# A change to a kernel

A Trainium2 kernel in Tile for eight cores. Each change is traced through the code before it is run; then its result is given, and at the end why.

## The reference

~~~python
import numpy as np
import jax
import jax.numpy as jnp
def _softmax(x, axis=-1):
    return jax.nn.softmax(x, axis=axis)
def _gelu(x):
    return jax.nn.gelu(x, approximate=True)
def _silu(x):
    return jax.nn.silu(x)
def _sigmoid(x):
    return jax.nn.sigmoid(x)
def _layernorm(x, axis=-1, eps=1e-05):
    m = jnp.mean(x, axis=axis, keepdims=True)
    v = jnp.var(x, axis=axis, keepdims=True)
    return (x - m) / jnp.sqrt(v + eps)
def _scatter_add(tgt, idx, src, axis=0):
    return tgt.at[idx].add(src)
def _segment_sum(src, seg, n):
    return jax.ops.segment_sum(src, seg, n)
kernel_name = 'mk_seq_preln_d1_jaxref_r8_780300'
def setup_float32(seed: int=0):
    np.random.seed(seed)
    _w = jnp.asarray
    def _L0_attn_setup():
        import jax, jax.numpy as jnp
        import numpy as np
        NUM_HEADS = 16
        def _l2_normalize_complex(z):
            n = jnp.sqrt(jnp.sum(jnp.abs(z) ** 2, axis=-1, keepdims=True))
            return z / n
        key = jax.random.key(0)
        k1, k2, k3, k4 = jax.random.split(key, 4)
        B, S, D = (4, 512, 256)
        scale = 1.0 / np.sqrt(D)
        return {'x': jax.random.normal(k1, (B, S, D), dtype=jnp.float32), 'W_q': jax.random.normal(k2, (D, D), dtype=jnp.float32) * scale, 'W_kv': jax.random.normal(k3, (D, D), dtype=jnp.float32) * scale, 'W_o': jax.random.normal(k4, (D, D), dtype=jnp.float32) * scale}
    _L0_attn_in = _L0_attn_setup()
    def _L0_ffn_setup():
        import jax, jax.numpy as jnp
        import numpy as np
        B_, S, D = (2, 256, 256)
        F_ = 1024
        R = 16
        H = 16
        HD = D // H
        MOD_SCALE = 0.1
        EPS = 1e-06
        def _rmsnorm(x, w):
            v = jnp.mean(x * x, axis=-1, keepdims=True)
            return x * jax.lax.rsqrt(v + EPS) * w
        def _attention(x, Wq, Wk, Wv, Wo):
            b, s, d = x.shape
            q = (x @ Wq.T).reshape(b, s, H, HD)
            k = (x @ Wk.T).reshape(b, s, H, HD)
            v = (x @ Wv.T).reshape(b, s, H, HD)
            scores = jnp.einsum('bqhd,bkhd->bhqk', q, k) / np.sqrt(HD).astype(np.float32)
            causal = jnp.tril(jnp.ones((s, s), bool))
            scores = jnp.where(causal, scores, jnp.finfo(scores.dtype).min)
            probs = jax.nn.softmax(scores, axis=-1)
            out = jnp.einsum('bhqk,bkhd->bqhd', probs, v).reshape(b, s, d)
            return out @ Wo.T
        key = jax.random.key(0)
        ks = jax.random.split(key, 12)
        sd = 0.02
        return {'hidden_states': jax.random.normal(ks[0], (B_, S, D), jnp.float32), 'ln1_w': jnp.ones((D,), jnp.float32), 'ln2_w': jnp.ones((D,), jnp.float32), 'Wq': jax.random.normal(ks[1], (D, D), jnp.float32) * sd, 'Wk': jax.random.normal(ks[2], (D, D), jnp.float32) * sd, 'Wv': jax.random.normal(ks[3], (D, D), jnp.float32) * sd, 'Wo': jax.random.normal(ks[4], (D, D), jnp.float32) * sd, 'A': jax.random.normal(ks[5], (D, R), jnp.float32) * (0.01 / np.sqrt(D)), 'B': jax.random.normal(ks[6], (R, F_), jnp.float32) * (0.01 / np.sqrt(R)), 'W_in_base': jax.random.normal(ks[7], (F_, D), jnp.float32) * sd, 'W_up_base': jax.random.normal(ks[8], (F_, D), jnp.float32) * sd, 'W_down': jax.random.normal(ks[9], (D, F_), jnp.float32) * sd}
    _L0_ffn_in = _L0_ffn_setup()
    _d = {'L0_attn_x': _L0_attn_in['x'], 'L0_attn_W_q': _L0_attn_in['W_q'], 'L0_attn_W_kv': _L0_attn_in['W_kv'], 'L0_attn_W_o': _L0_attn_in['W_o'], 'L0_ffn_ln1_w': _L0_ffn_in['ln1_w'], 'L0_ffn_ln2_w': _L0_ffn_in['ln2_w'], 'L0_ffn_Wq': _L0_ffn_in['Wq'], 'L0_ffn_Wk': _L0_ffn_in['Wk'], 'L0_ffn_Wv': _L0_ffn_in['Wv'], 'L0_ffn_Wo': _L0_ffn_in['Wo'], 'L0_ffn_A': _L0_ffn_in['A'], 'L0_ffn_B': _L0_ffn_in['B'], 'L0_ffn_W_in_base': _L0_ffn_in['W_in_base'], 'L0_ffn_W_up_base': _L0_ffn_in['W_up_base'], 'L0_ffn_W_down': _L0_ffn_in['W_down']}
    _x0 = _d['L0_attn_x']
    _d['L0_attn_x'] = jax.random.normal(jax.random.fold_in(jax.random.key(0), 1), (1, 1024, 256), dtype=_x0.dtype)
    del _x0
    return _d
def reference_float32(L0_attn_x, L0_attn_W_q, L0_attn_W_kv, L0_attn_W_o, L0_ffn_ln1_w, L0_ffn_ln2_w, L0_ffn_Wq, L0_ffn_Wk, L0_ffn_Wv, L0_ffn_Wo, L0_ffn_A, L0_ffn_B, L0_ffn_W_in_base, L0_ffn_W_up_base, L0_ffn_W_down):
    def _L0_attn_ref(x, W_q, W_kv, W_o):
        import jax, jax.numpy as jnp
        import numpy as np
        NUM_HEADS = 16
        def _l2_normalize_complex(z):
            n = jnp.sqrt(jnp.sum(jnp.abs(z) ** 2, axis=-1, keepdims=True))
            return z / n
        B, S, D = x.shape
        H = NUM_HEADS
        hd = D // H
        q = (x @ W_q.T).reshape(B, S, H, hd)
        kv = (x @ W_kv.T).reshape(B, S, H, hd)
        qf = jnp.fft.fft(q, axis=-1)
        kvf = jnp.fft.fft(kv, axis=-1)
        qf = _l2_normalize_complex(qf)
        kvf = _l2_normalize_complex(kvf)
        kvf = jnp.cumsum(kvf, axis=1)
        qv = qf * kvf
        values_hat = jnp.fft.ifft(qv, axis=-1).real.astype(x.dtype)
        values_hat = values_hat.reshape(B, S, D)
        return values_hat @ W_o.T
    def _L0_ffn_ref(hidden_states, ln1_w, ln2_w, Wq, Wk, Wv, Wo, A, B, W_in_base, W_up_base, W_down):
        import jax, jax.numpy as jnp
        import numpy as np
        B_, S, D = (2, 256, 256)
        F_ = 1024
        R = 16
        H = 16
        HD = D // H
        MOD_SCALE = 0.1
        EPS = 1e-06
        def _rmsnorm(x, w):
            v = jnp.mean(x * x, axis=-1, keepdims=True)
            return x * jax.lax.rsqrt(v + EPS) * w
        def _attention(x, Wq, Wk, Wv, Wo):
            b, s, d = x.shape
            q = (x @ Wq.T).reshape(b, s, H, HD)
            k = (x @ Wk.T).reshape(b, s, H, HD)
            v = (x @ Wv.T).reshape(b, s, H, HD)
            scores = jnp.einsum('bqhd,bkhd->bhqk', q, k) / np.sqrt(HD).astype(np.float32)
            causal = jnp.tril(jnp.ones((s, s), bool))
            scores = jnp.where(causal, scores, jnp.finfo(scores.dtype).min)
            probs = jax.nn.softmax(scores, axis=-1)
            out = jnp.einsum('bhqk,bkhd->bqhd', probs, v).reshape(b, s, d)
            return out @ Wo.T
        residual = hidden_states
        x = _rmsnorm(hidden_states, ln1_w)
        attn = _attention(x, Wq, Wk, Wv, Wo)
        mod = MOD_SCALE * jnp.tanh(attn @ A)
        h = _rmsnorm(residual, ln2_w)
        gate_pre = h @ W_in_base.T + mod * (h @ A) @ B
        gate = jax.nn.silu(gate_pre)
        up = h @ W_up_base.T
        mlp_out = gate * up @ W_down.T
        return residual + mlp_out
    x = L0_attn_x
    x = x + _L0_attn_ref(_layernorm(x, axis=-1), L0_attn_W_q, L0_attn_W_kv, L0_attn_W_o)
    x = x + _L0_ffn_ref(_layernorm(x, axis=-1), L0_ffn_ln1_w, L0_ffn_ln2_w, L0_ffn_Wq, L0_ffn_Wk, L0_ffn_Wv, L0_ffn_Wo, L0_ffn_A, L0_ffn_B, L0_ffn_W_in_base, L0_ffn_W_up_base, L0_ffn_W_down)
    return x
_drawn_inputs = setup_float32
def setup_float32(seed=0):
    import zlib
    import numpy as np
    out = dict(_drawn_inputs(seed))
    spreads = {'L0_ffn_ln1_w': (1.0, 0.6), 'L0_ffn_ln2_w': (1.0, 0.6)}
    factors = {'L0_ffn_Wq': 64.0,
     'L0_ffn_Wk': 64.0,
     'L0_ffn_Wv': 64.0,
     'L0_ffn_Wo': 64.0,
     'L0_ffn_A': 64.0,
     'L0_ffn_B': 64.0,
     'L0_ffn_W_in_base': 3.098,
     'L0_ffn_W_up_base': 3.048,
     'L0_ffn_W_down': 3.063}
    for name, (base, spread) in spreads.items():
        noise = np.random.default_rng([zlib.crc32(name.encode()), seed]).standard_normal(out[name].shape)
        drawn = base * np.exp(spread * noise) if base else spread * noise
        out[name] = jnp.asarray(drawn.astype(out[name].dtype))
    for name, factor in factors.items():
        out[name] = (out[name] * factor).astype(out[name].dtype)
    return out
def setup_inputs():
    return {k: jnp.asarray(v).astype(jnp.bfloat16) for k, v in setup_float32(0).items()}
def reference(**inputs):
    out = reference_float32(**{k: v.astype(jnp.float32) for k, v in inputs.items()})
    return jax.tree.map(lambda v: v.astype(jnp.bfloat16), out)
~~~

## The kernel

This version passes the check below.

~~~python
import numpy as np
import ml_dtypes
from concourse import mybir
import concourse.bass as bass
from concourse.replica_groups import CoreAddress, get_dma_mask_from_physical, logical_to_physical_core_id
AF = mybir.ActivationFunctionType
AL = mybir.AluOpType
AX = mybir.AxisListType
BF = mybir.dt.bfloat16
F32 = mybir.dt.float32
EN = mybir.EngineType
NEG = -1.0e30
ONES2 = 1.0019378662109375
ALL8 = ("core_a", "core_b", "hbm")
PLAN = '''
N00*4 N01*3 N00 N01 N00 N01*2 N11 R00 N11 R01 N11*2 R11 N10*4 M01 M00 R10 N20 E00a N20 S010*3 N20 S010 N20 S010*3
M11 R20 X010 S000*2 N21 S000*5 E11a N21*3 X000 M10 R21 S111*3 E10a S111*3 N31 S101*2 X111 S101 N31 S101*3 N31*2 P00
P01 R31 X101 M20 N30 S110*4 E20a N30*3 X110 S201 S211 S201 S211 S201 S211 R30 S201 S211 S201 S211 N40 X201 N40*2
S210 N40 S210*3 X211 P11 R40 M30 X210 S100 N41 S100*3 E30a S200 N41 S200 N41*2 S200 X100 S200 N50 S310 R41 S310*3
N50*2 N51 X200 S301 N51*2 S301*3 P10 R50 X310 M40 N60 S311*4 E40a N60*2 X301 N61 S300*3 N61 S300 N61 X311 P21 R60
X300 P20 M50 S411 S400 S411 S400 S411 S400 E50a S400 S410*2 X411 S410*2 P30 X400 M60 S401 S510 S401 S510 S401 X410
S510 E60d S510 S500 S510*2 S500*5 S600 S610 X401 S600 S610 S600 S610 X500 S600 S610 S600 S610 P31 P41 P40 H00 U10 n0
G00a U11 X600 T10 P51 T11 V10a P50 P61 P60 T00 W10a n1 T01 U00 W00d U01 V00d
'''.split()
def input_shard_spec():
    return {"L0_attn_x": (None, ALL8, None)}
def _constants():
    j = np.arange(8)
    d = np.arange(16)
    c = np.cos(2 * np.pi * np.outer(d, j) / 16)
    s = np.sin(2 * np.pi * np.outer(d, j) / 16)
    alt = (-1.0) ** d
    dre, dim = c / 4.0, -s / 4.0
    dim[:, 0] = alt / 4.0
    ga1, ga2, gb = c / 8.0, -c / 8.0, -s / 8.0
    ga1[:, 0] = 1.0 / 16
    ga2[:, 0] = alt / 16
    gb[:, 0] = 0.0
    e8 = np.eye(8)
    dft = np.concatenate([np.kron(e8, dre), np.kron(e8, dim)], 1)
    inv = np.concatenate([np.kron(e8, ga1), np.kron(e8, ga2), np.kron(e8, gb)], 1)
    w = np.array([1.0] + [2.0] * 7)
    ss = np.kron(np.eye(16), np.outer(w, np.ones(8)))
    ident = np.eye(128)
    i = np.arange(128)
    mask = np.where(i[None, :] <= i[:, None], 0.0, NEG)
    def halves(m):
        h = m.reshape(2, 64, 128).transpose(1, 0, 2).reshape(64, 256)
        return np.concatenate([h, h], 0)
    idh, mkh = halves(ident), halves(mask)
    for p in (63, 127):
        idh[p, 128:192], idh[p, 192:256] = 1.0, 0.0
        mkh[p, 192:256] = NEG
    bdm = (i[:, None] // 16 == np.arange(8)[None, :]).astype(float)
    crit = np.concatenate([dft, ident, ss], 1)
    rest = np.concatenate([inv, idh, mkh, bdm], 1)
    cen = np.concatenate([np.eye(256) - 1.0 / 256, np.full((256, 1), 1.0 / 256)], 1)
    sgn = np.concatenate([np.full((256,), -1.0), [1.0]])
    cen = np.concatenate([cen[:128], cen[128:], np.broadcast_to(sgn, (128, 257))], 1)
    before = (np.arange(8)[None, :] < np.arange(8)[:, None]).astype(np.float32)
    before = np.ascontiguousarray(np.broadcast_to(before[:, None, :], (8, 128, 8)))
    return crit.astype(ml_dtypes.bfloat16), rest.astype(ml_dtypes.bfloat16), cen.astype(ml_dtypes.bfloat16), before
def kernel(tc, ins, outs):
    nc = tc.nc
    out = outs[0]
    crit_np, rest_np, cen_np, before_np = _constants()
    crit_d = nc.inline_tensor(crit_np, name="c_crit")
    rest_d = nc.inline_tensor(rest_np, name="c_rest")
    cen_d = nc.inline_tensor(cen_np, name="c_cen")
    before_d = nc.inline_tensor(before_np, name="c_before")
    groups = [list(range(8))]
    mm = nc.tensor.matmul
    with tc.sbuf_pool(name="sb", bufs=1) as sb, tc.psum_pool(name="ps", bufs=1) as ps:
        uid = [0]
        def psum(tag, shape, dt=F32):
            uid[0] += 1
            return ps.tile(shape, dt, name=f"{tag}{uid[0]}", tag=tag, bufs={"nat": 2, "st": 3, "o": 1}[tag])
        def act(o, i, func, **kw):
            nc.scalar.activation(out=o, in_=i, func=func, **kw)
        def evac(eng, o, i):
            if eng == "a":
                act(o, i, AF.Copy)
            else:
                nc.vector.tensor_copy(out=o, in_=i)
        def sbt(name, shape, dt=BF):
            return sb.tile(shape, dt, name=name)
        x_sb = sbt("x_sb", [128, 256])
        crit = sbt("crit", [128, 384])
        rest = sbt("rest", [128, 712])
        cen = sbt("cen", [128, 771])
        wq1 = sbt("wq1", [128, 2, 256])
        wkv1 = sbt("wkv1", [128, 2, 256])
        wo1 = sbt("wo1", [128, 2, 256])
        before = sbt("before", [128, 8], F32)
        lnw = sbt("lnw", [128, 4])
        lnf = sbt("lnf", [128, 4], F32)
        wqk = sbt("wqk", [128, 4, 256])
        wv = sbt("wv", [128, 2, 256])
        woa = sbt("woa", [128, 2, 256])
        amat = sbt("amat", [128, 2, 16])
        bmat = sbt("bmat", [16, 1024])
        win = sbt("win", [128, 8, 256])
        wup = sbt("wup", [128, 8, 256])
        wdn = sbt("wdn", [128, 2, 1024])
        tot_all = sbt("tot_all", [128, 8, 2], F32)
        qk = sbt("qk", [128, 2, 8, 128])
        vall = sbt("vall", [128, 8, 34])
        mod_all = sbt("mod_all", [128, 8, 16])
        out_all = sbt("out_all", [128, 8, 256])
        wz = sbt("wz", [128, 128])
        eps = sbt("eps", [128, 2], F32)
        ones = sbt("ones", [128, 128], F32)
        mxt = [sbt(f"mxt{i}", [128, 3, 128]) for i in range(3)]
        dft, ident, ssw = crit[:, 0:128], crit[:, 128:256], crit[:, 256:384]
        inv = rest[:, 0:192]
        idh = rest[:, 192:448].rearrange("p (a b) -> p a b", a=2)
        mkh = rest[:, 448:704].rearrange("p (a b) -> p a b", a=2)
        bdm = rest[:, 704:712]
        order = tc.manual_schedule(engines={EN.PE, EN.Activation, EN.DVE, EN.Pool, EN.SP})
        coll = tc.collective(
            replica_groups=groups,
            shared_outs=[tot_all[:], qk[:], vall[:], mod_all[:], out_all[:]],
            sems=7,
        )
        with order:
            nc.scalar.preload_act_table_set("natural_log_exp_and_others")
            nc.sync.dma_start(out=x_sb[:], in_=ins["L0_attn_x"][0, :, :])
            nc.sync.dma_start(out=crit[:], in_=crit_d[:, :])
            nc.sync.dma_start(out=wkv1[:], in_=ins["L0_attn_W_kv"][:, :].rearrange("(b p) i -> p b i", p=128))
            nc.sync.dma_start(out=wq1[:], in_=ins["L0_attn_W_q"][:, :].rearrange("(b p) i -> p b i", p=128))
            nc.sync.dma_start(out=wo1[:], in_=ins["L0_attn_W_o"][:, :].rearrange("(b p) i -> p b i", p=128))
            nc.sync.dma_start(out=cen[:], in_=cen_d[:, :])
            nc.sync.dma_start(out=rest[:], in_=rest_d[:, :])
            nc.vector.memset(wz[:].bitcast(F32), 0.0)
            nc.vector.memset(eps[:, 0:1], 1e-5)
            nc.vector.memset(eps[:, 1:2], 1e-11)
            nc.vector.memset(qk[:, 0].rearrange("p a b -> p (a b)").bitcast(F32), 0.0)
            nc.gpsimd.memset(qk[:, 1].rearrange("p a b -> p (a b)").bitcast(F32), ONES2)
            nc.gpsimd.memset(vall[:].rearrange("p a b -> p (a b)").bitcast(F32), ONES2)
            for t in mxt:
                nc.gpsimd.memset(t[:].rearrange("p a b -> p (a b)").bitcast(F32), 0.0)
            nc.vector.memset(ones[:], 1.0)
            for n, key in enumerate(("L0_ffn_Wq", "L0_ffn_Wk")):
                nc.sync.dma_start(out=wqk[:, 2 * n:2 * n + 2, :], in_=ins[key][:, :].rearrange("(b p) i -> p b i", p=128))
            nc.sync.dma_start(out=wv[:], in_=ins["L0_ffn_Wv"][:, :].rearrange("(b p) i -> p b i", p=128))
            nc.sync.dma_start(out=woa[:], in_=ins["L0_ffn_Wo"][:, :].rearrange("(b p) i -> p b i", p=128))
            pid = nc.sync.partition_id()
            nc.sync.dma_start(out=before[:], in_=before_d[bass.ds(pid, 1), :, :].rearrange("a p r -> (a p) r"))
            src = ins["L0_ffn_W_in_base"][:, :].rearrange("(b p) i -> p b i", p=128)
            for h in range(2):
                nc.sync.dma_start(out=win[:, 2 * h:2 * h + 2, :], in_=src[:, 2 * h:2 * h + 2, :])
            nc.gpsimd.dma_start(out=amat[:], in_=ins["L0_ffn_A"][:, :].rearrange("(b p) i -> p b i", p=128))
            with nc.allow_non_contiguous_dma(reason="small strided parameter loads"):
                nc.gpsimd.dma_start(out=lnw[:, 0:2], in_=ins["L0_ffn_ln1_w"][:].rearrange("(b p) -> p b", p=128))
                nc.gpsimd.dma_start(out=lnw[:, 2:4], in_=ins["L0_ffn_ln2_w"][:].rearrange("(b p) -> p b", p=128))
        with coll as cc, tc.manual_schedule(engines={EN.PE, EN.Activation, EN.DVE, EN.Pool, EN.SP}):
            st6 = sbt("st6", [128, 6], F32)
            mv = sbt("mv", [128, 2], F32)
            rs = sbt("rs", [128, 1], F32)
            xl = sbt("xl", [128, 256])
            nc.vector.bn_stats(out=st6[:], in_=x_sb[:])
            nc.vector.bn_aggr(out=mv[:], in_=st6[:])
            act(rs[:], mv[:, 1:2], AF.Ln, bias=eps[:, 0:1])
            act(rs[:], rs[:], AF.Exp, scale=-0.5)
            nc.vector.tensor_scalar(out=xl[:], in0=x_sb[:], scalar1=mv[:, 0:1], scalar2=rs[:], op0=AL.subtract, op1=AL.mult)
            dmean = sbt("dmean", [128, 2, 128])
            nc.gpsimd.tensor_scalar(out=dmean[:, 0], in0=ident, scalar1=mv[:, 0:1], scalar2=None, op0=AL.mult)
            dm32 = sbt("dm32", [128, 128], F32)
            nc.gpsimd.tensor_scalar(out=dm32[:], in0=ident, scalar1=mv[:, 0:1], scalar2=None, op0=AL.mult)
            nc.gpsimd.tensor_tensor(out=dmean[:, 1], in0=dm32[:], in1=dmean[:, 0], op=AL.subtract)
            wf = sbt("wf", [128, 2, 2, 2, 128])
            xt = sbt("xt", [128, 2, 128])
            ob = psum("o", [128, 512])
            def warm(n, dst=None):
                d = psum("st", [128, 128])[:] if dst is None else dst
                for _ in range(n):
                    mm(d, lhsT=wz[:], rhs=wz[:], start=True, stop=True)
            def fold(n, w):
                for ib in range(2):
                    p = psum("st", [128, 2, 128])
                    for o in range(2):
                        mm(p[:, :, 64 * o:64 * o + 64], lhsT=w[:, o, ib * 128:(ib + 1) * 128],
                           rhs=dft.rearrange("p (c f) -> p c f", c=2), start=True, stop=True)
                    evac("ad"[ib], wf[:, n, ib], p[:])
            def spectra(n):
                p = psum("nat", [128, 2, 128])[:]
                for c in range(2):
                    for ib in range(2):
                        mm(p[:, c, :], lhsT=wf[:, n, ib, c, :], rhs=xt[:, ib, :], start=ib == 0, stop=ib == 1)
                sq = sbt(f"sq{n}", [128, 2, 128])
                act(sq[:], p, AF.Square)
                return p, sq
            def norms(n, sq):
                s_p = psum("st", [128, 128])
                for c in range(2):
                    mm(s_p[:], lhsT=ssw, rhs=sq[:, c], start=c == 0, stop=c == 1)
                r = sbt(f"rn{n}", [128, 128], F32)
                act(r[:], s_p[:], AF.Ln)
                act(r[:], r[:], AF.Exp, scale=-0.5)
                return r
            warm(22)
            fold(0, wkv1)
            xt_p = psum("nat", [128, 2, 128], BF)
            for b in range(2):
                nc.tensor.transpose(xt_p[:, b, :], xl[:, b * 128:(b + 1) * 128], ident)
            nc.vector.tensor_copy(out=xt[:], in_=xt_p[:])
            fold(1, wq1)
            spk, sqk = spectra(0)
            spq, sqq = spectra(1)
            wot = sbt("wot", [128, 2, 257])
            def wotr(vb):
                p = psum("st", [128, 257])
                for o in range(2):
                    mm(p[:], lhsT=wo1[:, o, vb * 128:(vb + 1) * 128], rhs=cen[:, 257 * o:257 * o + 257], start=o == 0, stop=o == 1)
                nc.vector.tensor_copy(out=wot[:, vb], in_=p[:])
            wotr(0)
            rk = norms(0, sqk)
            wotr(1)
            wof = sbt("wof", [128, 3, 257])
            def wofold(m):
                p = psum("st", [128, 257])
                for vb in range(2):
                    mm(p[64 * vb:64 * vb + 64, :], lhsT=inv[:, 64 * m:64 * m + 64], rhs=wot[:, vb, :], start=True, stop=True)
                return p
            rq = norms(1, sqq)
            kn = sbt("kn", [128, 2, 128], F32)
            tot = sbt("tot", [128, 2], F32)
            for c in range(2):
                nc.vector.tensor_tensor_reduce(out=kn[:, c, :], in0=spk[:, c, :], in1=rk[:], scale=1.0, scalar=0.0,
                                               op0=AL.mult, op1=AL.add, accum_out=tot[:, c:c + 1])
            cc.remote_dma_broadcast_einops(tot_all[:], tot[:], remote_sem=cc.sems[0], repeat="R p c -> S p R c")
            cc.wait_inc(cc.sems[0], 16, acquire=[tot_all[:]])
            nc.gpsimd.tensor_copy(out=lnf[:], in_=lnw[:])
            nc.gpsimd.dma_start(out=bmat[:], in_=ins["L0_ffn_B"][:, :])
            nc.vector.memset(win[0:1, 4, 0:1], 0.0)
            src = ins["L0_ffn_W_in_base"][:, :].rearrange("(b p) i -> p b i", p=128)
            for h in range(2, 4):
                nc.sync.dma_start(out=win[:, 2 * h:2 * h + 2, :], in_=src[:, 2 * h:2 * h + 2, :])
            src = ins["L0_ffn_W_up_base"][:, :].rearrange("(b p) i -> p b i", p=128)
            for h in range(4):
                nc.sync.dma_start(out=wup[:, 2 * h:2 * h + 2, :], in_=src[:, 2 * h:2 * h + 2, :])
            src = ins["L0_ffn_W_down"][:, :].rearrange("(b p) i -> p b i", p=128)
            for b in range(2):
                for h in range(2):
                    nc.sync.dma_start(out=wdn[:, b, 512 * h:512 * h + 512], in_=src[:, b, 512 * h:512 * h + 512])
            w0 = wofold(0)
            act(wof[:, 0], w0[:], AF.Copy)
            w1 = wofold(1)
            act(wof[:, 1], w1[:], AF.Copy)
            w2 = wofold(2)
            act(wof[:, 2], w2[:], AF.Copy)
            x1_p = ob[:, 0:257]
            for z in range(2):
                mm(x1_p, lhsT=dmean[:, z], rhs=cen[:, 514:771], start=z == 0, stop=False)
            mm(x1_p[:, 0:256], lhsT=ident, rhs=x_sb[:], start=False, stop=False)
            qn = sbt("qn", [128, 2, 128], F32)
            kc = sbt("kc", [128, 2, 128], F32)
            def scan(c):
                nc.vector.tensor_tensor_scan(out=kc[:, c, :], data0=ones[:], data1=kn[:, c, :], initial=0.0, op0=AL.mult, op1=AL.add)
            scan(0)
            nc.vector.tensor_tensor(out=qn[:], in0=spq, in1=rq[:, None, :].to_broadcast([128, 2, 128]), op=AL.mult)
            scan(1)
            m_p = psum("st", [128, 2, 16])
            for vb in range(2):
                for o in range(2):
                    mm(m_p[:, vb, :], lhsT=woa[:, o, vb * 128:(vb + 1) * 128], rhs=amat[:, o, :], start=o == 0, stop=o == 1)
            m_sb = sbt("m_sb", [128, 2, 16])
            act(m_sb[:], m_p[:], AF.Copy)
            bd = sbt("bd", [128, 2, 8, 16])
            for vb in range(2):
                nc.gpsimd.tensor_tensor(out=bd[:, vb], in0=m_sb[:, vb:vb + 1, :].to_broadcast([128, 8, 16]),
                                        in1=bdm[:, :, None].to_broadcast([128, 8, 16]), op=AL.mult)
            wqkt = sbt("wqkt", [128, 2, 2, 2, 128])
            for n in range(2):
                tp = psum("st", [128, 2, 256], BF)
                for ib in range(2):
                    for vb in range(2):
                        nc.tensor.transpose(tp[:, ib, vb * 128:(vb + 1) * 128], wqk[:, 2 * n + vb, ib * 128:(ib + 1) * 128], ident)
                for ib in range(2):
                    evac("a", wqkt[:, n, ib].rearrange("p b (s d) -> p b s d", s=8), tp[:, ib].rearrange("p (s b d) -> p b s d", s=8, b=2))
            wint = sbt("wint", [128, 2, 1024])
            wupt = sbt("wupt", [128, 2, 1024])
            wdnt = sbt("wdnt", [128, 8, 256])
            def wtr(dst, src, ib, hf, eng, tag="st", at=0):
                tp = psum(tag, [128, 4, 128], BF) if isinstance(tag, str) else tag[:, 4 * at:4 * at + 4]
                for f in range(4):
                    nc.tensor.transpose(tp[:, f, :], src[:, 4 * hf + f, ib * 128:(ib + 1) * 128], ident)
                pair = dst[:, ib, 512 * hf:512 * hf + 512].rearrange("p (f c) -> p f c", f=4), tp[:, 0:4]
                if eng:
                    evac(eng, *pair)
                return pair
            w10 = wtr(wint, win, 1, 0, None)
            pm = sbt("pm", [128, 2, 8], F32)
            pref = sbt("pref", [128, 2], F32)
            for c in range(2):
                nc.vector.tensor_tensor_reduce(out=pm[:, c, :], in0=tot_all[:, :, c], in1=before[:], scale=1.0, scalar=0.0,
                                               op0=AL.mult, op1=AL.add, accum_out=pref[:, c:c + 1])
            pr = sbt("pr", [128, 2, 2, 128])
            for c in range(2):
                nc.vector.scalar_tensor_tensor(out=pr[:, c], in0=kc[:, c:c + 1, :].to_broadcast([128, 2, 128]), scalar=pref[:, c:c + 1],
                                               in1=qn[:], op0=AL.add, op1=AL.mult)
            evac("d", *w10)
            terms = [(0, 0, 0), (0, 1, 2), (1, 0, 2), (1, 1, 1)]
            for n, (kcix, qix, m) in enumerate(terms):
                mm(x1_p, lhsT=pr[:, kcix, qix, :], rhs=wof[:, m, :], start=False, stop=n == 3)
            rs2 = sbt("rs2", [128, 3], F32)
            junk = sbt("junk", [128, 256])
            act(junk[:], x1_p[:, 0:256], AF.Square, accum_out=rs2[:, 2:3])
            act(rs2[:, 0:1], rs2[:, 2:3], AF.Ln, scale=(1.0 + 1e-6) / 256, bias=eps[:, 1:2])
            act(rs2[:, 0:1], rs2[:, 0:1], AF.Exp, scale=-0.5)
            wtr(wint, win, 0, 0, "d")
            wvt_p = psum("st", [128, 2, 256])
            for ib in range(2):
                for vb in range(2):
                    mm(wvt_p[:, ib, vb * 128:(vb + 1) * 128], lhsT=wv[:, vb, ib * 128:(ib + 1) * 128],
                       rhs=bd[:, vb].rearrange("p h c -> p (h c)"), start=True, stop=True)
            wvt = sbt("wvt", [128, 2, 256])
            act(wvt[:], wvt_p[:], AF.Copy)
            wtr(wint, win, 0, 1, "a")
            tw = psum("nat", [128, 8, 128], BF)
            wa = [wtr(wint, win, 1, 1, None, tw, 0), wtr(wupt, wup, 0, 0, None, tw, 1)]
            for w in wa:
                evac("a", *w)
            u = sbt("u", [128, 256])
            ut1 = sbt("ut1", [128, 2, 128])
            ut2 = sbt("ut2", [128, 2, 128])
            ut_p = []
            for b in range(2):
                sl = slice(b * 128, (b + 1) * 128)
                nc.vector.tensor_scalar(out=u[:, sl], in0=x1_p[:, sl], scalar1=rs2[:, 0:1], scalar2=None, op0=AL.mult)
                ut_p.append(psum("st", [128, 128], BF))
                nc.tensor.transpose(ut_p[b][:], u[:, sl], ident)
            for b in range(2):
                nc.vector.tensor_scalar(out=ut1[:, b], in0=ut_p[b][:], scalar1=lnf[:, b:b + 1], scalar2=None, op0=AL.mult)
            qk_s = [sbt(f"qk_s{b}", [128, 2, 128]) for b in range(2)]
            qk_p = [psum(t, [128, 2, 128]) for t in ("nat", "st")]
            for ib in range(2):
                for b in range(2):
                    for n in range(2):
                        mm(qk_p[b][:, n, :], lhsT=wqkt[:, n, ib, b, :], rhs=ut1[:, ib, :], start=ib == 0 and n == 0, stop=ib == 1 and n == 1)
            for b in range(2):
                evac("da"[b], qk_s[b][:], qk_p[b][:])
            v_p = psum("nat", [128, 256])
            for ib in range(2):
                mm(v_p[:], lhsT=ut1[:, ib, :], rhs=wvt[:, ib, :], start=ib == 0, stop=ib == 1)
            v_s = sbt("v_s", [128, 256])
            act(v_s[:], v_p[:], AF.Copy)
            for b in range(2):
                nc.vector.tensor_scalar(out=ut2[:, b], in0=ut_p[b][:], scalar1=lnf[:, 2 + b:3 + b], scalar2=None, op0=AL.mult)
            tw = psum("nat", [128, 8, 128], BF)
            wd = [wtr(wupt, wup, 1, hf, None, tw, hf) for hf in range(2)]
            for w in wd:
                evac("d", *w)
            for b in range(2):
                cc.remote_dma_broadcast_einops(qk[64 * b:64 * b + 16], qk_s[b][:], remote_sem=cc.sems[1], rearrange="R (S d) g t -> S d g R t")
            cc.remote_dma_broadcast_einops(vall[:, :, 1:33], v_s[:], remote_sem=cc.sems[2], rearrange="R t (S f) -> S t R f")
            cc.wait_inc(cc.sems[1], 32, acquire=[qk[:]])
            cc.wait_inc(cc.sems[2], 16, acquire=[vall[:]])
            act(rs2[:, 1:2], rs2[:, 2:3], AF.Ln, scale=1.0 / 256, bias=eps[:, 0:1])
            act(rs2[:, 1:2], rs2[:, 1:2], AF.Exp, scale=-0.5)
            r1 = sbt("r1", [128, 2], F32)
            nc.gpsimd.tensor_scalar(out=r1[:, 0:1], in0=rs2[:, 1:2], scalar1=1.0, scalar2=None, op0=AL.add)
            nc.vector.tensor_copy(out=r1[:, 1:2], in_=x1_p[:, 256:257])
            res = sbt("res", [128, 256], F32)
            wtr(wupt, wup, 0, 1, "a")
            act(res[:], x1_p[:, 0:256], AF.Identity, scale=r1[:, 0:1], bias=r1[:, 1:2])
            res2 = sbt("res2", [128, 2, 256])
            nc.gpsimd.tensor_copy(out=res2[:, 0], in_=res[:])
            nc.gpsimd.tensor_tensor(out=res2[:, 1], in0=res[:], in1=res2[:, 0], op=AL.subtract)
            units = ((0, 1), (7,), (6,), (5,), (4,), (3,), (2,))
            blocks = [[(j, qt, kt) for j, qt in enumerate(un) for kt in range(qt + 1)] for un in units]
            o_f = ob[:, 0:272].rearrange("p (q c) -> p q c", q=8)
            pt = [sbt(f"pt{i}", [128, 2, 8, 128]) for i in range(3)]
            qm = [sbt(f"qm{i}", [128, 3, 128]) for i in range(3)]
            pts, qms = {}, {}
            od = ob[:, 384:512]
            SPLIT = (1,)
            def rows(h):
                return slice(64 * h, 64 * h + 64)
            def diag(p, r, c, natural):
                ops = []
                for z in range(2):
                    k = slice(64 * z, 64 * z + 64)
                    w, x = (idh[r, z, :], mkh[r, z, k]) if natural else (mkh[r, z, :], idh[r, z, k])
                    ops.append(lambda z=z, w=w, x=x: mm(p[:, c + 64 * z:c + 64 * z + 64], lhsT=w, rhs=x, start=False, stop=z == 1))
                return ops
            def fill(i, h, p):
                r = rows(h)
                ops, red, c = [], [], 0
                for j, qt in enumerate(units[i]):
                    nk, base, k = qt + 1, c, 0
                    while k < nk:
                        n = min(nk - k, 4 - (c // 128) % 4)
                        ops.append(lambda c=c, n=n, k=k, qt=qt, nk=nk: mm(
                            p[:, c:c + 128 * n], lhsT=qk[r, 0, qt, :], rhs=qk[r, 1, k:k + n, :], start=True, stop=k + n != nk))
                        c += 128 * n
                        k += n
                    ops += diag(p, r, c - 128, True)
                    red.append((j, base, c))
                return ops, red
            def scores(i, h, bl, p):
                r = rows(h)
                ops = []
                for s, (j, qt, kt) in enumerate(bl):
                    ops.append(lambda s=s, j=j, qt=qt, kt=kt: mm(p[:, 128 * s:128 * s + 128], lhsT=qk[r, 1, kt, :], rhs=qm[i % 3][r, j, :], start=True, stop=kt != qt))
                    if kt == qt:
                        ops += diag(p, r, 128 * s, False)
                return ops
            joint = (0, 5, 6)
            todo, tiles, reds = {}, {}, {}
            def step_N(i, h):
                key = ("N", i, h)
                if key not in todo:
                    if i in joint:
                        if ("n", i) not in tiles:
                            tiles["n", i] = psum("nat", [128, 2, 512])
                        p = tiles["n", i][:, h]
                    else:
                        p = tiles["n", i, h] = psum("nat", [128, 1024])
                    todo[key], reds[i] = fill(i, h, p)
                todo[key].pop(0)()
            def step_R(i, k):
                for j, c0, c1 in reds[i]:
                    if i not in joint:
                        nc.vector.tensor_reduce(out=mxt[i % 3][:, j, 32 + 64 * k:33 + 64 * k], in_=tiles["n", i, k][:, c0:c1], axis=AX.X, op=AL.max, negate=True)
                    elif j == k:
                        nc.vector.tensor_reduce(out=mxt[i % 3][:, j, 32:128:64], in_=tiles["n", i][:, :, c0:c1], axis=AX.X, op=AL.max, negate=True)
            def step_M(i, k):
                un = units[i]
                if i in SPLIT:
                    r = rows(k)
                    for w, x in ((mxt[i % 3][:, 0, r], ident), (ident[:, r], qk[:, 0, un[0], :])):
                        mm(od[r, :], lhsT=w, rhs=x, start=x is ident, stop=x is not ident)
                    return
                if ("m", i) not in tiles:
                    tiles["m", i] = od.rearrange("p (a b) -> p a b", a=1) if len(un) == 1 else psum("st", [128, 4, 128])
                p, j = tiles["m", i], len(un) - 1 - k
                mm(p[:, j], lhsT=mxt[i % 3][:, j, :], rhs=ident, start=True, stop=False)
                mm(p[:, j], lhsT=ident, rhs=qk[:, 0, un[j], :], start=False, stop=True)
            def step_E(i, k, eng):
                if i in SPLIT:
                    evac(eng, qm[i % 3][rows(k), 0, :], od[rows(k), :])
                else:
                    n = len(units[i])
                    evac(eng, qm[i % 3][:, 0:n], tiles["m", i][:, 0:n])
            def step_S(i, h, half):
                key = ("S", i, h, half)
                if key not in todo:
                    if i in joint and i:
                        if ("s", i) not in tiles:
                            tiles["s", i] = psum("nat", [128, 2, 4, 128])
                        todo[key] = scores(i, h, blocks[i], tiles["s", i][:, h].rearrange("p s q -> p (s q)"))
                    else:
                        p = tiles[i, h, half] = psum("st", [128, 512])
                        todo[key] = scores(i, h, blocks[i][4 * half:4 * half + 4], p)
                todo[key].pop(0)()
            def step_X(i, h, half):
                if i in joint and i:
                    n = len(blocks[i])
                    act(pt[i % 3][:, :, 0:n, :], tiles["s", i][:, :, 0:n], AF.Exp, scale=0.25)
                else:
                    n = len(blocks[i][4 * half:4 * half + 4])
                    act(pt[i % 3][:, h, 4 * half:4 * half + n, :], tiles[i, h, half][:].rearrange("p (s q) -> p s q", s=4)[:, 0:n], AF.Exp, scale=0.25)
            def step_P(i, h):
                if units[i][0] in (2, 3) and "last" not in tiles:
                    tiles["last"] = psum("st", [128, 2, 34])
                for s, (j, qt, kt) in enumerate(blocks[i]):
                    o = tiles["last"][:, qt - 2] if qt in (2, 3) else o_f[:, qt - 2 * (qt > 3)]
                    mm(o[:, 17 * h:17 * h + 17], lhsT=pt[i % 3][:, h, s, :], rhs=vall[:, kt, 17 * h:17 * h + 17], start=kt == 0, stop=kt == qt)
            ups = sbt("ups", [128, 8, 128])
            def proj(d, w, hf, stop, fbs=range(4)):
                for fb in fbs:
                    for ib in range(2):
                        c = 512 * hf + 128 * fb
                        mm(d[:, fb, :], lhsT=w[:, ib, c:c + 128], rhs=ut2[:, ib, :],
                           start=fb == 0 and ib == 0, stop=stop and fb == 3 and ib == 1)
            def step_U(hf, k):
                if k == 0:
                    tiles["u", hf] = psum("st", [128, 4, 128])
                proj(tiles["u", hf], wupt, hf, True, range(2 * k, 2 * k + 2))
            def step_V(hf, _, eng):
                evac(eng, ups[:, 4 * hf:4 * hf + 4], tiles["u", hf][:])
            def step_T(q, k):
                if k == 0:
                    tiles["t", q] = psum("nat", [128, 4, 256], BF)
                for f in range(2 * k, 2 * k + 2):
                    for o in range(2):
                        fb = 4 * q + f
                        nc.tensor.transpose(tiles["t", q][:, f, o * 128:(o + 1) * 128], wdn[:, o, fb * 128:(fb + 1) * 128], ident)
            def step_W(q, _, eng):
                evac(eng, wdnt[:, 4 * q:4 * q + 4, :], tiles["t", q][:])
            gate = []
            def GATE(hf):
                gate.append(psum("st", [128, 4, 128]))
                proj(gate[hf], wint, hf, False)
            rl = sbt("rl", [128, 8, 2], F32)
            on = sbt("on", [128, 8, 2, 16], F32)
            md = sbt("md", [128, 8, 16])
            def norm(o, q0, q1, parts):
                nc.vector.reciprocal(out=rl[:, q0:q1], in_=o[:, :, 0:34:33])
                nc.vector.tensor_tensor(out=on[:, q0:q1], in0=o[:, :, 1:33].rearrange("p q (h c) -> p q h c", h=2),
                                        in1=rl[:, q0:q1, :, None].to_broadcast([128, q1 - q0, 2, 16]), op=AL.mult)
                for d, p0, p1 in parts:
                    nc.vector.tensor_tensor(out=md[:, d:d + p1 - p0], in0=on[:, p0:p1, 0], in1=on[:, p0:p1, 1], op=AL.add)
            hat = sbt("hat", [16, 128], F32)
            def step_H(_, k):
                tiles["h"] = psum("st", [16, 128])
                for ib in range(2):
                    mm(tiles["h"][:], lhsT=amat[:, ib, :], rhs=ut2[:, ib, :], start=ib == 0, stop=ib == 1)
            def step_G(_, k, eng):
                if eng == "a":
                    act(hat[:], tiles["h"][:], AF.Copy, scale=0.1)
                else:
                    nc.vector.tensor_scalar(out=hat[:], in0=tiles["h"][:], scalar1=0.1, scalar2=None, op0=AL.mult)
            def step_n(k):
                if k == 0:
                    norm(o_f[:, 0:6], 0, 6, ((0, 0, 2), (4, 2, 6)))
                else:
                    norm(tiles["last"], 6, 8, ((2, 6, 8),))
            steps = dict(N=step_N, R=step_R, M=step_M, E=step_E, S=step_S, X=step_X, P=step_P, U=step_U, V=step_V, T=step_T, W=step_W, H=step_H, G=step_G, n=step_n)
            for word in PLAN:
                word, _, times = word.partition("*")
                for _ in range(int(times or 1)):
                    steps[word[0]](*(int(c) if c.isdigit() else c for c in word[1:]))
            nc.scalar.preload_act_table_set("silu_and_others")
            cc.remote_dma_broadcast_einops(mod_all[:], md[:], remote_sem=cc.sems[3], rearrange="R p S c -> S p R c")
            cc.wait_inc(cc.sems[3], 16, acquire=[mod_all[:]])
            GATE(0)
            GATE(1)
            mod_p = psum("nat", [16, 2, 512])
            for r in range(8):
                for z in range(2):
                    k = slice(64 * z, 64 * z + 64)
                    mm(mod_p[:, z, 0:64], lhsT=mod_all[k, r, :], rhs=ident[k, k], start=r == 0, stop=r == 7)
            th = sbt("th", [16, 2, 64], F32)
            act(th[:], mod_p[:, :, 0:64], AF.Tanh)
            warm(6, od)
            m2 = sbt("m2", [16, 128])
            nc.vector.tensor_tensor(out=m2[:], in0=th[:].rearrange("p a b -> p (a b)"), in1=hat[:], op=AL.mult)
            gs = sbt("gs", [128, 8, 128])
            gu = sbt("gu", [128, 8, 128])
            y_p = ob[:, 0:256]
            for fb in range(8):
                mm(gate[fb // 4][:, fb % 4, :], lhsT=bmat[:, fb * 128:(fb + 1) * 128], rhs=m2[:], start=False, stop=fb % 4 == 3)
            warm(4, od)
            for z in range(2):
                mm(y_p, lhsT=ident, rhs=res2[:, z], start=z == 0, stop=False)
            for k in range(4):
                sl = slice(2 * k, 2 * k + 2)
                act(gs[:, sl], gate[k // 2][:, 2 * (k % 2):2 * (k % 2) + 2], AF.Silu)
                nc.vector.tensor_tensor(out=gu[:, sl], in0=gs[:, sl], in1=ups[:, sl], op=AL.mult)
                for fb in range(2 * k, 2 * k + 2):
                    mm(y_p, lhsT=gu[:, fb, :], rhs=wdnt[:, fb, :], start=False, stop=fb == 7)
            y = sbt("y", [128, 256])
            act(y[:], y_p, AF.Copy)
            parts = ((1, 3), (3, 6), (6, 8))
            for arm in tc.SwitchCoreId([EN.Pool, EN.SP]):
                rank = arm.logical % 8
                me = logical_to_physical_core_id(arm.logical, arm.node_id_4)
                root = logical_to_physical_core_id(arm.logical - rank, arm.node_id_4)
                dst = CoreAddress.from_physical(root)
                mask = get_dma_mask_from_physical(me, root)
                if rank == 0:
                    rows8 = out[0, :, :].rearrange("(r p) f -> p r f", r=8, p=128)
                    nc.sync.dma_start(out=rows8[:, 0, :], in_=y[:])
                    for n, (r0, r1) in enumerate(parts):
                        total = 0
                        for r in range(r0, r1):
                            src = logical_to_physical_core_id(arm.logical + r, arm.node_id_4)
                            total += bin(get_dma_mask_from_physical(src, root)).count("1")
                        cc.wait_inc(cc.sems[4 + n], total, acquire=[out_all[:, r0:r1, :]])
                        nc.sync.dma_start(out=rows8[:, r0:r1, :], in_=out_all[:, r0:r1, :])
                else:
                    part = next(n for n, (r0, r1) in enumerate(parts) if r0 <= rank < r1)
                    cc.remote_dma(out_all[:, rank, :], y[:], remote_sem=cc.sems[4 + part], pid=dst.pnc, routing_id=dst.rid, dma_engine_mask=mask)
~~~

## The check

Each version is built for the chip and then run in the instruction-level simulator with its race detector on. The run must end, and the outputs must be finite and agree with the reference within bounds. A version can fail by a data race, a semaphore race, a deadlock, NaN or inf, wrong values, a read of memory that it has not written, or a refusal by the build. The simulator fills memory that was never written with NaN and refuses most reads of bytes that still belong to an earlier tile. Tile gives a tile its slot at its first write; tiles of one tag take their slots in the order in which the code first writes them, while other ready work may be reordered; a deadlock over slots is found when the kernel is built.

## Change 1, to the kernel above

~~~diff
--- before.py
+++ after.py
@@ -13,14 +13,15 @@
 ONES2 = 1.0019378662109375
 ALL8 = ("core_a", "core_b", "hbm")
 PLAN = '''
-N00*4 N01*3 N00 N01 N00 N01*2 N11 R00 N11 R01 N11*2 R11 N10*4 M01 M00 R10 N20 E00a N20 S010*3 N20 S010 N20 S010*3
-M11 R20 X010 S000*2 N21 S000*5 E11a N21*3 X000 M10 R21 S111*3 E10a S111*3 N31 S101*2 X111 S101 N31 S101*3 N31*2 P00
-P01 R31 X101 M20 N30 S110*4 E20a N30*3 X110 S201 S211 S201 S211 S201 S211 R30 S201 S211 S201 S211 N40 X201 N40*2
-S210 N40 S210*3 X211 P11 R40 M30 X210 S100 N41 S100*3 E30a S200 N41 S200 N41*2 S200 X100 S200 N50 S310 R41 S310*3
-N50*2 N51 X200 S301 N51*2 S301*3 P10 R50 X310 M40 N60 S311*4 E40a N60*2 X301 N61 S300*3 N61 S300 N61 X311 P21 R60
-X300 P20 M50 S411 S400 S411 S400 S411 S400 E50a S400 S410*2 X411 S410*2 P30 X400 M60 S401 S510 S401 S510 S401 X410
-S510 E60d S510 S500 S510*2 S500*5 S600 S610 X401 S600 S610 S600 S610 X500 S600 S610 S600 S610 P31 P41 P40 H00 U10 n0
-G00a U11 X600 T10 P51 T11 V10a P50 P61 P60 T00 W10a n1 T01 U00 W00d U01 V00d
+N00*3 N01 N00 N01*3 N00*2 N01*2 N11 R00 N11 R01 N11*2 R11 N10*4 M01 M00 R10 N20 E00a N20 S010*2 N20 S010 N20 S010*4
+M11 R20 X010 S000*2 N21 S000*5 E11a N21*3 X000 M10 R21 S110*3 N30 E10a S110 S111*2 N30 S111 X110 S111 N30*2 S111*2
+P00 S100*2 R30 S100 X111 S100 N31 S101*3 N31 S101*2 X100 S101 N31*2 M20 R31 N40 E20a X101 S210 N40 S210 N40*2 S210
+S200 S210 S200*2 R40 S200 P11 X210 M30 S201 N41 S201 X200 S201*2 E30d S201 N41 N50 N41*2 S211*2 X201 S211 N50 R41
+N50 S211*2 S300 N51 S300*3 X211 N51*2 P01 H00 X300 P10 R50 M40 N60 S310*3 E40a N60 S310 N60 J00a N61 S301*4 X310
+N61*2 P21 R60 P20 X301 M50 S311 S400 S311 S400 S311 S400 S311 E50a S400 S410*3 X311 S410 P30 X400 M60 P31 S411 S500
+S411 S500 S411 S500 X410 E60d S500 S510 S500*2 S510*3 S401 S510 S401 S510 S401 S600 S610 X411 S600 S610 S600 S610
+S600 S610 X401 S600 S610 U00 X500 U10 P40 P41 U01 X600 n0 U11 T10 P51 V00a P50 P61 P60 T00 V10a n1 T11 T01 W10d G00
+G10 W00d
 '''.split()
 def input_shard_spec():
     return {"L0_attn_x": (None, ALL8, None)}
@@ -490,9 +491,6 @@
             def step_W(q, _, eng):
                 evac(eng, wdnt[:, 4 * q:4 * q + 4, :], tiles["t", q][:])
             gate = []
-            def GATE(hf):
-                gate.append(psum("st", [128, 4, 128]))
-                proj(gate[hf], wint, hf, False)
             rl = sbt("rl", [128, 8, 2], F32)
             on = sbt("on", [128, 8, 2, 16], F32)
             md = sbt("md", [128, 8, 16])
@@ -507,17 +505,20 @@
                 tiles["h"] = psum("st", [16, 128])
                 for ib in range(2):
                     mm(tiles["h"][:], lhsT=amat[:, ib, :], rhs=ut2[:, ib, :], start=ib == 0, stop=ib == 1)
-            def step_G(_, k, eng):
+            def step_J(_, k, eng):
                 if eng == "a":
                     act(hat[:], tiles["h"][:], AF.Copy, scale=0.1)
                 else:
                     nc.vector.tensor_scalar(out=hat[:], in0=tiles["h"][:], scalar1=0.1, scalar2=None, op0=AL.mult)
+            def step_G(hf, _):
+                gate.append(psum("st", [128, 4, 128]))
+                proj(gate[hf], wint, hf, False)
             def step_n(k):
                 if k == 0:
                     norm(o_f[:, 0:6], 0, 6, ((0, 0, 2), (4, 2, 6)))
                 else:
                     norm(tiles["last"], 6, 8, ((2, 6, 8),))
-            steps = dict(N=step_N, R=step_R, M=step_M, E=step_E, S=step_S, X=step_X, P=step_P, U=step_U, V=step_V, T=step_T, W=step_W, H=step_H, G=step_G, n=step_n)
+            steps = dict(N=step_N, R=step_R, M=step_M, E=step_E, S=step_S, X=step_X, P=step_P, U=step_U, V=step_V, T=step_T, W=step_W, H=step_H, J=step_J, G=step_G, n=step_n)
             for word in PLAN:
                 word, _, times = word.partition("*")
                 for _ in range(int(times or 1)):
@@ -525,8 +526,6 @@
             nc.scalar.preload_act_table_set("silu_and_others")
             cc.remote_dma_broadcast_einops(mod_all[:], md[:], remote_sem=cc.sems[3], rearrange="R p S c -> S p R c")
             cc.wait_inc(cc.sems[3], 16, acquire=[mod_all[:]])
-            GATE(0)
-            GATE(1)
             mod_p = psum("nat", [16, 2, 512])
             for r in range(8):
                 for z in range(2):
~~~

### Trace

1. The diff, in order.
 - `PLAN` gets a new order. It drives PSUM tags `nat` (2 slots), `st` (3 slots) and `o` (1, tile `ob`), and SBUF rings `mxt`, `qm` and `pt` (index i%3).
 - `GATE` is removed as a function.
 - The old `step_G` body becomes `step_J`, which writes `hat`. A new `step_G(hf, _)` allocates an `st` tile and runs `proj(gate[hf], wint, hf, False)`.
 - `steps` gains `J`.
 - The two `GATE` calls after `cc.wait_inc(cc.sems[3]...)` disappear.
 No semaphore, shape or SBUF tile changes.

2. Is every op list drained exactly, given `todo[key].pop(0)()`? One pop too many would raise; one too few would lose a matmul.
 - `fill` sizes: unit 0 has 1+2 for qt 0 and 1+2 for qt 1, so 6. Units 1 to 4 have 2+2=4. Units 5 and 6 have 1+2=3.
 - Plan: N00 3+1+2=6, N01 1+3+2=6, N11 4, N10 4, N20 4, N21 4, N30 1+1+2, N31 1+1+2, N40 1+1+2, N41 1+1+2, N50 1+1+1, N51 1+2, N60 3, N61 1+2.
 - `scores` sizes: unit 0 is 3+4=7; unit 1 halves 4 and 6; unit 2 4 and 5; unit 3 4 and 4; unit 4 4 and 3; unit 5 6; unit 6 5.
 - Plan: S010 2+1+4, S000 2+5, S110 3+1, S111 2+1+1+2, S100 2+1+1, S101 3+2+1, S210 3+1, S200 1+2+1, S201 1+1+2+1, S211 2+1+2, S300 1+3, S310 3+1, S301 4, S311 4, S400 4, S410 3+1, S411 3, S401 3, S500 1+1+1+1+2=6, S510 1+3+1+1=6, S600 and S610 3+1+1=5.
 All counts agree.

3. Is each consumer behind its producers in code order?
 - R00 comes after `N01*2 N11`, so both heads of the joint tile are filled. R50 follows `N51*2`, and R60 follows `N61*2`.
 - X110 follows the fourth S110. X111 follows the sixth S111. X201 follows the fifth S201. X311 follows the fourth S311. X500 follows the last S510, and X600 the last S610.
 - P11 follows X110 and X111; P20 follows X201; P21 follows X211; P30 follows X301; P31 follows X311; P40 follows X401; P41 follows X411; P51 and P50 follow X500; P61 and P60 follow X600.
 - M30 follows R30 and R31; M40 follows R41; each E follows its M, and E11a and E10a precede S110 and S100 respectively. E20a, E30d, E40a, E50a and E60d precede S210, S300, S400, S500 and S600.
 No read precedes its write.

4. Do the three-deep rings overwrite live data, which would be a wrong value even though ordered?
 - `pt[0]`: X300 comes right after `P01 H00`, with P00 earlier; X600 comes after P30 and P31.
 - `pt[1]`: X400 is after P11 and P10. `pt[2]`: X500 is after P21 and P20.
 - `qm[0]`: E30d is after all S00/S01 pops, and E60d is after the last S311. `qm[1]`: E40a is after the last S101. `qm[2]`: E50a is after the last S211.
 - `mxt[0]`: R30 is after M01 and M00, and R60 after M30. `mxt[1]`: R40 is after M10. `mxt[2]`: R50 is after M20.
 Each old reader stands earlier, so Tile's dependency holds the writer behind it.

5. Can `st` run out, with a needed release standing later in the code? Tiles in first-write order, with last use: m0 (E00a), s010 (X010), s000 (X000), s110 (X110), s111 (X111), s100 (X100), s101 (X101), s210 (X210), s200 (X200), s201 (X201), s211 (X211), s300 (X300), h (J00a), s310 (X310), s301 (X301), s311 (X311), s400 (X400), s410 (X410), s411 (X411), s401 (X401), u0 (V00a), u1 (V10a), last (n1), gate0, gate1.
 - s100 opens after X110, with only s111 live. h opens after X211, with only s300 live. s310 opens after X300, with h live. s301 opens after J00a.
 - The tightest: `S410*3` opens with s311 and s400 live, making three; P51 opens `last` with u0 and u1 live, making three.
 - G00 comes after V00a, V10a and n1, so all three slots are releasable; G10 then makes two, and no `st` tile follows, since the later `warm` calls write `od`.
 Even strict rotation works: at each opening, the tile three places back has had its last use. No cycle.

6. The `nat` tag: n0 (R01), n11 (R11), n10 (R10), n20 (R20), n21 (R21), n30 (R30), n31 (R31), n40 (R40), n41 (R41), n5 (R50), n6 (R60), s5 (X500), s6 (X600), t1 (W10d), t0 (W00d), mod_p.
 - N11 opens beside n0; N10 opens after R01 and R11. N50 opens while n41 lives, and n40 ended at R40. S600 opens beside s5. T10 opens after X600; T00 opens beside t1. `mod_p` opens after W10d and W00d.
 Never more than two are live.

7. Could a `start=True` in `ob` clear bits in the middle of an accumulation, as the Trainium skill's "PSUM — Partial Sum Buffer" describes for a whole bank by quadrants? `step_P` runs kt 0 to qt for each query tile inside one call, and `step_M` issues its pair inside one call, so on the PE queue neither splits the other. Finished sums survive since only bits are cleared. E reads of `od` share the bank with P writes, and both go through tile `ob`, where Tile orders pairs in a bank.

8. What of `ob` at the end? n0 reads `o_f[:, 0:6]`, and P40 and P41 precede it; P51, P50, P61 and P60 write `tiles["last"]`. `x1_p` was last read by `res` and `r1`, both above the plan loop. `y_p` and `warm(6, od)` come after n0. This is the same separation as step 7 needs.

9. Do the gates survive from G00/G10 until `bmat` accumulates onto them? `proj` starts once, at fb=0 and ib=0; other blocks find cleared bits and overwrite, and the last `stop` is False. `mm(gate[fb // 4]..., start=False, stop=fb % 4 == 3)` adds later. Each gate fills its own bank (4·128 fp32 = 2 KiB), and nothing later opens an `st` tile. `gate.append` in the order G00, G10 makes `gate[0]` and `gate[1]` match. `wint` is complete: wtr (1,0), (0,0), (0,1), (1,1), all evacuated above.

10. Argument parsing: `J00a` calls `step_J(0, 0, "a")`, and `G10` calls `step_G(1, 0)`; signatures fit. `H00` reads `amat` and `ut2`, both written before the plan. `hat` is written by J00a through `act(... AF.Copy, scale=0.1)`, a PSUM read to SBUF by ScalarE, long before `m2`. V00a follows U01 and V10a follows U11. W10d follows T11, and W00d follows T01; DVE copying a bf16 PSUM tile to SBUF is a legal read.

11. Do different row tiles meet in one bank? Heads 0 and 1 use contraction rows 0-63 and 64-127. N00/N01 interleave into `[:, h]` of [128,2,512], one 2 KiB bank each; S500/S510 and S600/S610 likewise; S311/S400 use separate `st` tiles. A reused slot has an X or R between its two users. No PE-PE collision appears.

12. Removed blocks: the `GATE` calls carried no explicit wait of their own, and `mod_p` still follows `cc.wait_inc(cc.sems[3], 16, acquire=[mod_all[:]])`. `md` is finished by n1 before the broadcast.

13. Weighing: no count, order, slot or ring disagreement was found. The riskiest new access is the gate's early accumulation held open in `st` across the broadcast; it is closed by `n1` and `V10a` preceding `G00` and by no later `psum("st", ...)`. The forecast is a pass.

Verdict before the run: it passes the check (chance of passing: 94 in 100).

### Result

The version passed the check.

## Why change 1 passed

A near version produced NaN or inf:

~~~text
concourse.bass_interp.WorkerFailure: Worker process crashed during simulation: 1 (exit code 1), 2 (exit code 1), 3 (exit code 1), 4 (exit code 1), 5 (exit code 1), 6 (exit code 1), 7 (exit code 1), 8 (exit code 1)
Worker 1 raised bass_rust.NonfiniteError: dt.float32@nat63_719_set:[[1024, 128], [1, 1024]]_acted has 89 nonfinite elements, 0.067901611328125%
(The other workers' errors are in this exception's `raised`, and on stderr.)
~~~

From that version to this one (the hunks that bear on the fault; 4 others are left out):

~~~diff
--- before.py
+++ after.py
@@ -14,12 +14,13 @@
 ALL8 = ("core_a", "core_b", "hbm")
 PLAN = '''
-N00*3 N01 N00 N01*2 N00 N01 N00 N01*2 N11 R00 N11 R01 N11*2 R11 N10*4 M01 M00 R10 N20 E00a N20 S010*3 N20 S010 N20
-S010*3 M11 R20 X010 S000*2 N21 S000*5 E11a N21*3 X000 M10 R21 S110*3 N30 E10a S110 S111*2 N30 S111 X110 S111 N30*2
-S111*2 P01 P00 S101 R30 S101 X111 S101*2 N31 S101*2 S100 N31 S100*2 N31 X101 S100 N31 M20 R31 N40 E20a X100 N40 S210
-N40 S210 N40 S200 S210 S200 S210 S200 R40 S200 X210 N41 S201*5 N41*3 M30 X200 R41 P10 S211 N50 S211*2 E30a S211*2
-N50*2 X201 N51 S301*4 N51 X211 N51 M40 R50 S311 N60 S311 X301 S311*2 N60*2 S310 E40a S310*2 X311 S310 N61 S400*2
-X310 N61*2 S400*2 S300*3 R60 S300 P20 X400 M50 H00 X300 P11 G00d P21 M60 S401*3 S410*2 E50a E60d S410*2 S411 X401
-S411*2 S500 S510 S500 S510 X410 S500 S510 S500 S510 S500 S510 S500 S510 S600 S610 S600 S610 S600 S610 S600 S610 X411
-S600 S610 P40 X500 P30 P31 U00 P41 U01 X600 n0 U10 P51 P50 T10 V00a P61 P60 U11 n1 T11 V10a T00 W10d T01 W00d
+N00*3 N01 N00 N01*3 N00*2 N01*2 N11 R00 N11 R01 N11*2 R11 N10*4 M01 M00 R10 N20 E00a N20 S010*2 N20 S010 N20 S010*4
+M11 R20 X010 S000*2 N21 S000*5 E11a N21*3 X000 M10 R21 S110*3 N30 E10a S110 S111*2 N30 S111 X110 S111 N30*2 S111*2
+P00 S100*2 R30 S100 X111 S100 N31 S101*3 N31 S101*2 X100 S101 N31*2 M20 R31 N40 E20a X101 S210 N40 S210 N40*2 S210
+S200 S210 S200*2 R40 S200 P11 X210 M30 S201 N41 S201 X200 S201*2 E30d S201 N41 N50 N41*2 S211*2 X201 S211 N50 R41
+N50 S211*2 S300 N51 S300*3 X211 N51*2 P01 H00 X300 P10 R50 M40 N60 S310*3 E40a N60 S310 N60 J00a N61 S301*4 X310
+N61*2 P21 R60 P20 X301 M50 S311 S400 S311 S400 S311 S400 S311 E50a S400 S410*3 X311 S410 P30 X400 M60 P31 S411 S500
+S411 S500 S411 S500 X410 E60d S500 S510 S500*2 S510*3 S401 S510 S401 S510 S401 S600 S610 X411 S600 S610 S600 S610
+S600 S610 X401 S600 S610 U00 X500 U10 P40 P41 U01 X600 n0 U11 T10 P51 V00a P50 P61 P60 T00 V10a n1 T11 T01 W10d G00
+G10 W00d
 '''.split()
 def input_shard_spec():
~~~

The weakest place is `od`, a single scratch region. For units 1 to 6, `step_M` writes it (`tiles["m", i] = od.rearrange(...)`, or `od[r, :]` for unit 1) and `step_E` copies it into `qm[i % 3]`. No pool tag separates the units, so `PLAN` alone must finish each unit's E before the next unit's M. Tile orders the accesses as the code lists them; it does not restore an overwritten value. This version keeps `M50` … `E50a` … `M60` … `E60d`.

The near plan has `M50 H00 X300 P11 G00d P21 M60 S401*3 S410*2 E50a E60d`. `M60` replaces unit 5's result before `E50a` reads it, so `qm[2]` gets unit 6's queries (tile 2) with their maximum. Counting `psum` calls, `nat63` is unit 5's score tile, first written by `S500` and read by `X500`: 2·4·128 = 1024 columns, as the message prints. Key tile 3 was never in tile 2's maximum, so the exponentials can overflow; 89 of 131072 are nonfinite, which is the printed 0.0679 %. The overflow is the likely mechanism; the message names only the tile. The deciding rule comes from the code: one buffer, read before its next write.

The trace in hindsight. The forecast was right, but the reason that the near run shows to matter was not given. One phrase of step 11, "an X or R between its two users", is loose, since an E, J, V or W step is what frees some of the reused slots. Steps 2, 5 and 6 recount correctly and settle the op counts and slots. Step 3 says "each E follows its M", which is true, but asks nothing about the next M. Step 4 checks rings of three and omits `od`, whose depth is one. Step 7 treats `od` for cleared bits and bank ordering, not for a value lost between two units. Step 13 therefore names the gates as riskiest. The pass settles that no slot cycle arises and the gates survive in the simulator; no run on a chip was made.

To carry over. When a plan of steps is reordered, list every hand-shared scratch region such as `od` and check that each value's last reader precedes the next writer, since correct dependencies still deliver an overwritten value.
